# A change to a kernel

A Trainium2 kernel in raw Bass. Each change is traced through the code before it is run; then its result is given, and at the end why.

## The inputs

From the reference program:

~~~python
kernel_name = 'mk_lm_tower_d4_tok_ids512_r4_7ccc0a'
~~~

The reference program's inputs, by name, type and shape:

~~~text
x: int32 [8, 512]
L0_tok_conv_w: float32 [128, 8000, 3]
L0_attn_W_q: float32 [128, 128]
L0_attn_W_k: float32 [128, 128]
L0_attn_W_v: float32 [512, 128]
L0_attn_W_out: float32 [128, 512]
L0_ffn_gfc1_w: float32 [128, 128]
L0_ffn_gfc1_b: float32 [128]
L0_ffn_gfc2_w: float32 [8, 128]
L0_ffn_gfc2_b: float32 [8]
L0_ffn_W1: float32 [512, 128]
L0_ffn_b1: float32 [512]
L0_ffn_W2: float32 [128, 512]
L0_ffn_b2: float32 [128]
L0_ffn_ln_g: float32 [128]
L0_ffn_ln_b: float32 [128]
L0_ffn_tv_W1: float32 [8, 512, 128]
L0_ffn_tv_b1: float32 [8, 512]
L0_ffn_tv_W2: float32 [8, 128, 512]
L0_ffn_tv_b2: float32 [8, 128]
L0_ffn_tv_ln_g: float32 [8, 128]
L0_ffn_tv_ln_b: float32 [8, 128]
L1_attn_W_Q: float32 [128, 128]
L1_attn_W_K: float32 [128, 128]
L1_attn_W_V: float32 [128, 128]
L1_attn_W_G: float32 [128, 128]
L1_attn_W_O: float32 [128, 128]
L1_attn_gn_weight: float32 [128]
L1_attn_gn_bias: float32 [128]
L1_ffn_gate_weight: float32 [1, 128, 8]
L1_ffn_experts: float32 [8, 128, 128]
L2_attn_Wx: float32 [128, 64]
L2_attn_Wt: float32 [128, 64]
L2_attn_bt: float32 [64]
L2_attn_Wa: float32 [64, 1]
L2_attn_ba: float32 [1]
L2_ffn_router_w: float32 [8, 128]
L2_ffn_w_gate: float32 [8, 128, 256]
L2_ffn_w_up: float32 [8, 128, 256]
L2_ffn_w_down: float32 [8, 256, 128]
L3_attn_W: float32 [384, 128]
L3_attn_b: float32 [384]
L3_ffn_gate_w: float32 [64, 128]
L3_ffn_w1: float32 [64, 128, 64]
L3_ffn_w3: float32 [64, 128, 64]
L3_ffn_w2: float32 [64, 64, 128]
L3_ffn_sw1: float32 [128, 128]
L3_ffn_sw3: float32 [128, 128]
L3_ffn_sw2: float32 [128, 128]
~~~

## The kernel

This version passes the check below. Parts that the changes do not touch are left out, as marked.

~~~python
import numpy as np
import concourse.bass as bass
from concourse import mybir
from contextlib import ExitStack
F32 = mybir.dt.float32
I32 = mybir.dt.int32
U32 = mybir.dt.uint32
ALU = mybir.AluOpType
ACT = mybir.ActivationFunctionType
AX = mybir.AxisListType
P = 128
B, T, D = 8, 512, 128
NC_ = T // P
NT = B * NC_
# ... lines 15 to 18 left out
PAIRS = B // 2
LN_EPS = 1e-5
CE, CH, CAP = 64, 64, 256
ROUTE_SCALE = 2.5
# ... lines 23 to 29 left out
    def sb(self, name, shape, dtype=F32):
        return self.enter_context(self.nc.sbuf_tensor(name, shape, dtype))
# ... lines 32 to 35 left out
class Signal:
    def __init__(self, ctx, nc, name, per=0):
        self.sem = ctx.semaphore(name)
        self.per = per
    def at(self, i, k):
        return i * self.per + k
# ... lines 42 to 65 left out
        self.ctx, self.nc, self.dram = ctx, nc, dram
        self.h_more = self.sb("h", [P, NT + 2 * NC_, D])
        self.h = self.h_more[:, 0:NT, :]
        self.bank = [ctx.enter_context(nc.psum_tensor(f"bank{n}", [P, T], F32)) for n in range(8)]
        self.w = {}
        self.loaded = {}
        self.load_log = []
    def sb(self, name, shape, dtype=F32):
        return self.ctx.enter_context(self.nc.sbuf_tensor(name, shape, dtype))
    def load(self, layer, name):
        src = self.dram[name]
        self.load_log.append(name)
        t = layer.enter_context(self.nc.sbuf_tensor(f"w_{name}_{len(self.load_log)}", list(src.shape), src.dtype))
        s = layer.semaphore(f"loaded_{name}_{len(self.load_log)}")
        self.w[name] = t
        self.loaded[name] = s
        return t, s, src
# ... lines 83 to 89 left out
    ids = m.sb("ids", [P, NT], I32)
# ... lines 91 to 93 left out
        def _(sp):
            for _, t, s, src in loads + rest:
                sp.dma_start(t[:, :], src).then_inc(s, 16)
            sp.wait_ge(gathered[B - 1].sem, 16 * NC_)
            sp.dma_start(m.queues[0:CE * CAP, :].rearrange("(n p r) d -> p n (r d)", p=P, r=4),
                         m.zeros[:, :].rearrange("p (o x) -> p o x", o=1).broadcast_to([P, CE * CAP // T, T])).then_inc(m.queues_zero, 16)
        @block.gpsimd
        def _(pool):
            pool.dma_start(ids[:, :], m.dram["ids"]).then_inc(ids_in.sem, 16)
            pool.wait_ge(ids_in.sem, 16)
            for n in range(NT):
                pool.indirect_dma_start(
                    out=rows[:, n, :], out_offset=None, in_=m.dram["table"],
                    in_offset=bass.IndirectOffsetOnAxis(ap=ids[:, n:n + 1].bitcast(U32), axis=0),
                ).then_inc(gathered[n // NC_].sem, 16)
# ... lines 109 to 122 left out
                nc.tensor.matmul(out[:, :, :], w["ident"][:, :], g[:, :, D:2 * D], start=False, stop=False)
# ... lines 124 to 127 left out
        def _(dve):
            for b in range(B):
                dve.wait_ge(summed.sem, b + 1)
                nc.vector.tensor_copy(m.h[:, b * NC_:(b + 1) * NC_, :],
                                      m.bank[b % 4][:, :].rearrange("p (c d) -> p c d", c=NC_)).then_inc(copied.sem, 1)
# ... lines 133 to 135 left out
    def __init__(self, ctx, nc, m, tag, slots=(0, 1), tiles=NC_):
        self.nc, self.m, self.tiles = nc, m, tiles
        self.slots = slots
# ... lines 139 to 141 left out
        self.root = Signal(ctx, nc, tag + "_norm_root", n)
        self.ready = Signal(ctx, nc, tag + "_norm_ready", n)
    def vector_stats(self, dve, i, src):
        nc, m = self.nc, self.m
        for k, s in enumerate(self.slots):
            for c in range(self.tiles):
                last = nc.vector.bn_stats(m.nstat[s][:, c, :], part(src[k], c))
            last.then_inc(self.step.sem, 1)
# ... lines 150 to 160 left out
    def vector_scale(self, dve, i, src, out):
        nc, m = self.nc, self.m
        for k, s in enumerate(self.slots):
            dve.wait_ge(self.root.sem, self.root.at(i, k + 1))
            for c in range(self.tiles):
                last = nc.vector.tensor_scalar(out[k][:, c, :], part(src[k], c), m.nmv[s][:, c, 0:1],
                                               m.nrstd[s][:, c:c + 1], ALU.subtract, ALU.mult)
            last.then_inc(self.ready.sem, 1)
    def pair(self, i):
        return [self.m.h_more[:, bass.ds((2 * i + s) * NC_, NC_), :] for s in range(2)]
    def vector(self, dve, i, src, out):
        self.vector_stats(dve, i, src)
        self.vector_aggr(dve, i)
        self.vector_scale(dve, i, src, out)
    def gpsimd(self, pool, i):
        for k, s in enumerate(self.slots):
            pool.wait_ge(self.var.sem, self.var.at(i, k + 1))
            self.nc.gpsimd.tensor_tensor(self.m.nrstd[s][:, 0:self.tiles], self.m.nrstd[s][:, 0:self.tiles], self.m.minus_half[:, 0:self.tiles],
                                         ALU.pow).then_inc(self.root.sem, 1)
def linear_attention(ctx, nc, m):
    S = range(2)
    sig = lambda name, per: Signal(ctx, nc, "la_" + name, per)
    norm = Norm(ctx, nc, m, "la")
    xt_ps, xt_sb = sig("xt_ps", 2), sig("xt_sb", 2)
# ... lines 185 to 190 left out
    sc_ps, a_sb = sig("sc_ps", 16), sig("a_sb", 16)
    av_ps, ot_sb = sig("av_ps", 8), sig("ot_sb", 8)
    y_ps, h_sb = sig("y_ps", 2), sig("h_sb", 2)
    NS = NC_ - 1
    XN, XT = m.XN, m.XT
    QT, KT, EX = m.t512a, m.t512b, m.t512c
    KM, A, V, KTOK, ST, OT = m.KM, m.A, m.V, m.KTOK, m.ST, m.OT
# ... lines 198 to 218 left out
                    nc.vector.tensor_tensor_scan(EX[s][:, 0, :], w["ones"][:, :], KT[s][:, :], 0.0, ALU.mult, ALU.add).then_inc(z_step.sem, 1)
# ... lines 220 to 252 left out
        def _(pool):
            norm.gpsimd(pool, 0)
            with pool.Fori(0, PAIRS) as i:
                norm.gpsimd(pool, i + 1)
# ... lines 257 to 291 left out
                        last = nc.tensor.transpose(m.bank[4 * s][:, c * P:(c + 1) * P], XN[s][:, c, :], w["ident"][:, :])
# ... lines 293 to 307 left out
                        last = nc.tensor.transpose(m.bank[4 * s + 1][:, c * P:(c + 1) * P], KT[s][:, c * P:(c + 1) * P], w["ident"][:, :])
# ... lines 309 to 368 left out
    S = range(2)
    sig = lambda name, per: Signal(ctx, nc, "mf_" + name, per)
# ... lines 371 to 373 left out
    late = [(n, *m.load(ctx, n)) for n in ("gfc1", "gfc1_b", "gfc2_rep", "gfc2_b", "task_b1", "b1", "ln_coef", "ln_rows",
                                            "task_b2", "gate_row", "gate_pad")]
# ... lines 376 to 389 left out
    norm, norm2 = Norm(ctx, nc, m, "mf"), Norm(ctx, nc, m, "mf2")
    xt_ps, xt_sb, gh_ps, gh_sb = sig("xt_ps", 2), sig("xt_sb", 2), sig("gh_ps", 2), sig("gh_sb", 2)
    gate_ps, gate_sb, small_ps, small_sb = sig("gate_ps", 0), sig("gate_sb", 0), sig("small_ps", 0), sig("small_sb", 0)
    gs_sb, xn_kept = sig("gs_sb", 2), sig("xn_kept", 32)
    XN = m.XN
    m1_ps, m1_sb, m2_ps, m2_sb = sig("m1_ps", 2), sig("m1_sb", 2), sig("m2_ps", 2), sig("m2_sb", 2)
    f_ps, f_sb, o_ps, r_sb, sc_sb, hb_sb, h_sb = (sig("f_ps", 8), sig("f_sb", 8), sig("o_ps", 2), sig("r_sb", 2), sig("sc_sb", 2),
                                                  sig("hb_sb", 2), sig("h_sb", 2))
    over = lambda v, n=NC_: v.rearrange("p (o t) -> p o t", o=1).broadcast_to([P, n, v.shape[-1]])
    with nc.Block() as block:
        @block.sync
        def _(sp):
            for _, t, sem, src in late:
                sp.dma_start(t[:, :], src).then_inc(sem, 16)
            sp.dma_start(W1, m.dram["W1"]).then_inc(w1_in, 16)
            sp.dma_start(W2, m.dram["W2"]).then_inc(w2_in, 16)
            with sp.Fori(0, PAIRS) as i:
                for s in S:
                    sp.wait_ge(norm.ready.sem, norm.ready.at(i, s + 1))
                    sp.dma_start(m.XNA[:, bass.ds((2 * i + s) * NC_, NC_), :], XN[s][:, :, :]).then_inc(xn_kept.sem, 16)
# ... lines 410 to 436 left out
                    nc.vector.tensor_scalar(gb2[s][:, :], w["ones"][:, 0:P], grow[:, bass.ds(2 * i + s, 1)], w["gate_row"][:, 1:2],
                                            ALU.mult, ALU.add).then_inc(gs_sb.sem, 1)
# ... lines 439 to 467 left out
        def _(pool):
            norm.gpsimd(pool, 0)
            with pool.Fori(0, PAIRS) as i:
                norm.gpsimd(pool, i + 1)
            pool.wait_ge(small_sb.sem, 2)
            with pool.Fori(0, PAIRS) as i:
                for s in S:
                    hs = m.h[:, bass.ds((2 * i + s) * NC_, NC_), :]
                    nc.gpsimd.tensor_tensor(hs, hs, over(lngb[:, D:2 * D]), ALU.add).then_inc(hb_sb.sem, 1)
                norm2.gpsimd(pool, i)
# ... lines 478 to 504 left out
                        last = nc.tensor.transpose(m.bank[4 * s][:, c * P:(c + 1) * P], XN[s][:, c, :], w["ident"][:, :])
# ... lines 506 to 551 left out
def retention(ctx, nc, m):
    S = range(2)
    sig = lambda name, per: Signal(ctx, nc, "re_" + name, per)
    w = m.w
    late = [(n, *m.load(ctx, n)) for n in ("r_wvt", "center", "r_wq", "r_wk", "r_wg", "r_wo", "gn", "decay_q0", "decay_q1", "decay_k")]
    XN, XT, KT, KTOK = m.XN, m.XT, m.t512b, m.KTOK
    G, TH = [m.t512c[s][:, 0, :] for s in S], [m.t512c[s][:, 1, :] for s in S]
    A = [m.big[:, s * 8 * T:(s + 1) * 8 * T].rearrange("p (u c a t) -> p u c a t", u=8, c=2, a=2) for s in S]
    VP = [[m.big[:, (16 + 2 * s + par) * T:(17 + 2 * s + par) * T].rearrange("p (c n) -> p c n", c=NC_) for par in range(2)] for s in S]
    V = [m.big[:, (20 + s) * T:(21 + s) * T].rearrange("p (c n) -> p c n", c=NC_) for s in S]
    Y, SQ = [m.big[:, (22 + s) * T:(23 + s) * T] for s in S], [m.ST[s][:, 1, :] for s in S]
    ST = [m.ST[s][:, 0, :] for s in S]
# ... lines 564 to 568 left out
    norm = Norm(ctx, nc, m, "re")
    wv_ps, wv_sb, zeroed = sig("wv_ps", 0), sig("wv_sb", 0), sig("zeroed", 0)
    xt_ps, xt_sb, q_ps, q_sb, k_ps, k_sb = sig("xt_ps", 2), sig("xt_sb", 2), sig("q_ps", 2), sig("q_sb", 2), sig("k_ps", 2), sig("k_sb", 2)
    g_ps, g_sb, v_ps, v_sb, kt_ps, kt_sb = sig("g_ps", 2), sig("g_sb", 2), sig("v_ps", 2), sig("v_sb", 2), sig("kt_ps", 2), sig("kt_sb", 2)
    st_ps, st_sb, sc_ps, a_sb, av_ps = sig("st_ps", 6), sig("st_sb", 6), sig("sc_ps", 8), sig("a_sb", 16), sig("av_ps", 2)
    sq_sb, y_sb, var_ps, var_sb, root, rstd, wide_ps = (sig("sq_sb", 2), sig("y_sb", 2), sig("var_ps", 2), sig("var_sb", 2), sig("root", 1),
                                                        sig("rstd", 1), sig("wide_ps", 2))
    spread = sig("spread", 2)
    gn_sb, sum_sb, th_sb, z_sb, y_ps, h_sb = sig("gn_sb", 2), sig("sum_sb", 2), sig("th_sb", 2), sig("z_sb", 2), sig("y_ps", 2), sig("h_sb", 2)
    NS = NC_ - 1
    QB, KB, TB, OB = m.bank[0:2], m.bank[2:4], m.bank[6:8], m.bank[4:6]
# ... lines 580 to 584 left out
        def _(sp):
            for _, t, sem, src in late:
                sp.dma_start(t[:, :], src).then_inc(sem, 16)
        @block.gpsimd
        def _(pool):
            for s in S:
                for par in range(2):
                    nc.gpsimd.memset(VP[s][par][:, :, :], 0.0).then_inc(zeroed.sem, 1)
            pool.wait_ge(zeroed.sem, 4)
            for i in range(PAIRS):
                norm.gpsimd(pool, i)
# ... lines 596 to 709 left out
                        last = nc.tensor.transpose(TB[s][:, c * P:(c + 1) * P], XN[s][:, c, :], w["ident"][:, :])
# ... lines 711 to 725 left out
                        last = nc.tensor.transpose(KB[s][:, c * P:(c + 1) * P], KT[s][:, c * P:(c + 1) * P], w["ident"][:, :])
# ... lines 727 to 785 left out
                        last = nc.tensor.matmul(OB[s][:, c * P:(c + 1) * P], SQ[s][:, c * P:(c + 1) * P], w["ident"][:, :], start=True, stop=True)
# ... lines 787 to 817 left out
def balanced_experts(ctx, nc, m):
    S = range(2)
    E, M, ITERS = 8, T // 8, 8
    BE = B * E
    sig = lambda name, per: Signal(ctx, nc, "be_" + name, per)
    w = m.w
    late = [(n, *m.load(ctx, n)) for n in ("gate_w", "experts", "later_expert")]
    XN, XT, XTA = m.XN, m.XT, m.XTA
    G = m.big[:, 0:NC_ * BE]
# ... lines 827 to 838 left out
    norm = Norm(ctx, nc, m, "be")
    xt_ps, xt_sb, xt_kept, lg_ps, lg_sb = sig("xt_ps", 2), sig("xt_sb", 2), sig("xt_kept", 32), sig("lg_ps", 2), sig("lg_sb", 2)
# ... lines 841 to 846 left out
    y_ps, yw_sb, yr_sb, h_sb = sig("y_ps", 8), sig("yw_sb", 8), sig("yr_sb", 8), sig("h_sb", 2)
    with nc.Block() as block:
# ... lines 849 to 866 left out
        def _(dve):
# ... lines 868 to 880 left out
            nc.vector.tensor_copy(colsum[:, :], m.w["ones"][:, 0:BE]).then_inc(lg_sb.sem, 1)
# ... lines 882 to 897 left out
            def link(ins):
                chain[0] += 1
                ins.then_inc(pick.sem, 1)
                dve.wait_ge(pick.sem, chain[0])
# ... lines 902 to 915 left out
            link(nc.vector.tensor_tensor_scan(PRE[0:BE, :], w["ones"][0:BE, :], EQ[0:BE, :], 0.0, ALU.mult, ALU.add))
# ... lines 917 to 925 left out
            with dve.Fori(0, PAIRS) as i:
                hs = [m.h[:, bass.ds((2 * i + s) * NC_, NC_), :] for s in S]
# ... lines 928 to 947 left out
        def _(pool):
            norm.gpsimd(pool, 0)
            with pool.Fori(0, PAIRS) as i:
                norm.gpsimd(pool, i + 1)
# ... lines 952 to 1016 left out
class Top2:
# ... lines 1018 to 1027 left out
    def vector(self, dve, i, values):
        nc, E, rows = self.nc, self.E, self.rows
        over = lambda v: v.rearrange("p (n o) -> p n o", o=1).broadcast_to([P, rows, E])
        n = [0]
        def link(ins):
            n[0] += 1
            ins.then_inc(self.step.sem, 1)
            dve.wait_ge(self.step.sem, self.step.at(i, n[0]))
# ... lines 1036 to 1045 left out
def attention_and_experts(ctx, nc, m):
    S = range(2)
    U, GQ, CG = 64, 64, 4
# ... lines 1049 to 1053 left out
    late = [(n, *m.load(ctx, n)) for n in ("a_wx", "a_wt", "a_bt", "a_wa", "a_ba", "router", "ramp")]
    XN, XT = m.XN, m.XT
# ... lines 1056 to 1061 left out
    EX = [m.t512a[g] for g in range(2)]
# ... lines 1063 to 1066 left out
    xt_ps, xt_sb, kq_ps, kq_sb, xa_kept = sig("xt_ps", 2), sig("xt_sb", 2), sig("kq_ps", 2), sig("kq_sb", 2), sig("xa_kept", 32)
# ... lines 1068 to 1071 left out
    E, H = 8, 256
    HB = H // P
    UNITS = [(e, s) for e in range(E) for s in S]
    NU = len(UNITS)
# ... lines 1076 to 1087 left out
    TH = lambda u: m.ST[0][:, u // 2 % 2, half(u)]
# ... lines 1089 to 1093 left out
    top = Top2(ctx, nc, m, "rf", 2, E)
    x_ps, x_sb, lg_ps, lg_sb = sig("xt_ps", 1), sig("xt_sb", 1), sig("lg_ps", 1), sig("lg_sb", 1)
    wstep, e2_in, e2_sb, w_sb = sig("wstep", 4), sig("e2_in", 1), sig("e2_sb", 1), sig("w_sb", 1)
    gu_ps, th_sb, a1_sb, ac_sb = sig("gu_ps", NU), sig("th_sb", NU), sig("a1_sb", NU), sig("ac_sb", NU)
    at_ps, at_sb, dn, y_ps, h_sb = sig("at_ps", NU // 2), sig("at_sb", NU // 2), sig("dn", NU // 2), sig("y_ps", 1), sig("h_sb", 1)
    zeroed = sig("zeroed", 0)
    GU = lambda u: m.bank[3 + u % 3]
    TR, OUT = m.bank[6], m.bank[7][:, 0:2 * D]
# ... lines 1102 to 1109 left out
    COUNT = PAIRS * NC_
# ... lines 1111 to 1114 left out
    with nc.Block() as block:
        @block.sync
        def _(sp):
            for _, t, sem, src in late:
                sp.dma_start(t[:, :], src).then_inc(sem, 16)
            sp.wait_ge(ones_in.sem, 1)
            with sp.Fori(0, PAIRS) as i:
                for s in S:
                    sp.wait_ge(norm.ready.sem, norm.ready.at(i, s + 1))
                    sp.dma_start(XA[:, bass.ds((2 * i + s) * NC_, NC_), 0:D], XN[s][:, :, :]).then_inc(xa_kept.sem, 16)
            sp.dma_start(wgu[:, :, :].rearrange("p e n -> p (e n)"), m.dram["wgu"]).then_inc(wgu_in, 16)
            sp.dma_start(wd[:, :, :, :].rearrange("p e a d -> p (e a d)"), m.dram["wdown"]).then_inc(wd_in, 16)
        @block.gpsimd
        def _(pool):
            nc.gpsimd.memset(XA[:, :, D:D + 1], 1.0).then_inc(ones_in.sem, 1)
            nc.gpsimd.memset(zero[:, :], 0.0).then_inc(zeroed.sem, 1)
            norm.gpsimd(pool, 0)
            with pool.Fori(0, PAIRS) as i:
                norm.gpsimd(pool, i + 1)
            with pool.Fori(0, COUNT) as n:
                norm2.gpsimd(pool, n)
        @block.vector
        def _(dve):
# ... lines 1138 to 1160 left out
            def route(j, tile, step):
# ... lines 1162 to 1176 left out
                if step == SHARES:
# ... lines 1178 to 1184 left out
                    over = lambda v: v.rearrange("p (n o) -> p n o", o=1).broadcast_to([P, 2, E])
# ... lines 1186 to 1400 left out
def batch_attention(ctx, nc, m):
# ... lines 1402 to 1404 left out
    late = [(n, *m.load(ctx, n)) for n in ("b_w", "b_b", "b_col", "first_row", "head_win")]
    L = B
# ... lines 1407 to 1409 left out
    V = [m.big[:, o + n * L * D:o + (n + 1) * L * D] for n in range(2)]
    QT, KT = m.big[:, o + 2 * L * D:o + 3 * L * D], m.big[:, o + 3 * L * D:o + 4 * L * D]
    QK = [m.KM[l // 4][:, 2 * (l % 4):2 * (l % 4) + 2, :].rearrange("p a t -> p (a t)") for l in range(L)]
    SC, MK, EX, SH = m.t512a[0][:, :], m.t512a[1][:, :], m.t512b[0][:, :], m.t512b[1][:, :]
    slot = lambda l: 2 * (l % 4) + l // 4
    mx = ctx.sb("ba_mx", [P, L * NH])
    some = ctx.sb("ba_some", [P, L * NH])
    XN, XT = m.XN, m.XT
    TURN = [m.bank[0], m.bank[1]]
    QP, KP, VP = [m.bank[2], m.bank[3]], [m.bank[0], m.bank[1]], [m.bank[2], m.bank[3]]
    SP, SPT, OUT = m.bank[4], m.bank[5], [m.bank[6], m.bank[7]]
    norm = Norm(ctx, nc, m, "ba")
    xt_ps, xt_sb, q_ps, q_sb, k_ps, k_sb, v_ps, v_sb = (sig(n, 2) for n in ("xt_ps", "xt_sb", "q_ps", "q_sb", "k_ps", "k_sb", "v_ps", "v_sb"))
    qk, sc_ps, sh_sb, sct_ps, st, ex_in, ex_sb = sig("qk", L), sig("sc_ps", 2), sig("sh_sb", 1), sig("sct_ps", 1), sig("st", 8), sig("ex_in", 1), sig("ex_sb", 1)
    pv, sum_ps, h_sb = sig("pv", L), sig("sum_ps", 2), sig("h_sb", 2)
# ... lines 1425 to 1431 left out
    with nc.Block() as block:
        @block.sync
        def _(sp):
            for _, t, s, src in late:
                sp.dma_start(t[:, :], src).then_inc(s, 16)
        @block.gpsimd
        def _(pool):
            for c in range(NC_):
                norm.gpsimd(pool, c)
        @block.vector
        def _(dve):
# ... lines 1443 to 1449 left out
            for c in range(NC_):
# ... lines 1451 to 1468 left out
                def link(ins):
                    n[0] += 1
                    ins.then_inc(st.sem, 1)
                    dve.wait_ge(st.sem, st.at(c, n[0]))
# ... lines 1473 to 1518 left out
        def _(pe):
            for name in ("b_w", "first_row", "b_b", "head_win"):
                pe.wait_ge(m.loaded[name], 16)
            def project(c):
# ... lines 1523 to 1529 left out
                for s in S:
# ... lines 1531 to 1533 left out
                    nc.tensor.matmul(QP[s][:, :], w["b_w"][:, 0:D], XT[s][:, :], start=True, stop=True).then_inc(q_ps.sem, 1)
                for s in S:
                    nc.tensor.matmul(KP[s][:, :], w["b_w"][:, D:2 * D], XT[s][:, :], start=True, stop=True).then_inc(k_ps.sem, 1)
# ... lines 1537 to 1546 left out
            for c in range(NC_):
# ... lines 1548 to 1566 left out
                for half in S:
                    pe.wait_ge(pv.sem, pv.at(c, 4 * half + 4))
                    if c:
                        pe.wait_ge(h_sb.sem, h_sb.at(c - 1, half + 1))
# ... lines 1571 to 1575 left out
def capacity_mixture(ctx, nc, m):
    m.w13 = ctx.sb("w13", [P, CE, 2 * CH])
    m.w13_in, m.w2_in = ctx.semaphore("loaded_w13"), ctx.semaphore("loaded_w2")
    m.w2 = m.big[:, NT * D:NT * D + CE // 2 * 2 * D].rearrange("p (q n) -> p q n", n=2 * D)
    m.place = ctx.sb("place", [P, PAIRS, 4 * NC_])
    m.share = ctx.sb("share", [P, PAIRS, 4 * NC_])
    capacity_routing(ctx, nc, m)
    capacity_experts(ctx, nc, m)
    capacity_combine(ctx, nc, m)
def capacity_routing(ctx, nc, m):
# ... lines 1586 to 1612 stand in the diff
            for _, t, sem, src in late:
# ... lines 1614 to 1631 stand in the diff
                        for k in range(2):
# ... lines 1633 to 1743 stand in the diff
    S = range(2)
    sig = lambda name, per: Signal(ctx, nc, "ce_" + name, per)
    w = m.w
    w13, w2 = m.w13, m.w2
    QC = CAP // P
    X = [m.KM[0][:, u, :] for u in range(UN)]
    Y = [m.KM[1][:, u, :] for u in range(UN)]
    XT = [m.XT[s] for s in S]
    TH = [m.t512a[s] for s in S]
# ... lines 1753 to 1756 left out
    x_free, xt_ps, xt_sb, gu_ps, th_sb, a_sb = (sig(n, UN) for n in ("x_free", "xt_ps", "xt_sb", "gu_ps", "th_sb", "a_sb"))
    aa_sb, at_ps, at_sb, y_ps, y_sb = (sig(n, UN) for n in ("aa_sb", "at_ps", "at_sb", "y_ps", "y_sb"))
# ... lines 1759 to 1768 left out
    with nc.Block() as block:
        @block.sync
        def _(sp):
            with sp.Fori(0, NI) as i:
                for u in range(UN):
                    sp.wait_ge(x_free.sem, x_free.at(i, u + 1))
                    sp.dma_start(nd(X[u]), rows(m.queues, i * UN + u)).then_inc(x_in[u].sem, 16)
# ... lines 1776 to 1791 left out
        def _(dve):
            with dve.Fori(0, NI) as i:
                def last_part(u):
                    dve.wait_ge(y_ps.sem, y_ps.at(i, u + 1))
# ... lines 1796 to 1813 left out
        def _(act):
            with act.Fori(0, NI) as i:
                for u in range(UN + 2):
# ... lines 1817 to 1821 left out
                    if 1 <= u <= UN:
# ... lines 1823 to 1826 left out
                        nc.scalar.activation(TH[v % 2][:, 0:2 * QC * CH].rearrange("p (a f) -> p a f", f=CH),
                                             GU(v)[:, :].rearrange("p (a f) -> p a f", f=2 * CH)[:, :, 0:CH], ACT.Tanh, scale=0.5).then_inc(th_sb.sem, 1)
                    if 2 <= u:
                        v = u - 2
                        act.wait_ge(at_ps.sem, at_ps.at(i, v + 1))
                        if v >= ROOM:
                            act.wait_ge(y_ps.sem, y_ps.at(i, v - ROOM + 1))
                        nc.scalar.copy(AT[v % 2], AP_(v)[:, 0:QC * P]).then_inc(at_sb.sem, 1)
                act.wait_ge(y_ps.sem, y_ps.at(i, UN))
        @block.tensor
        def _(pe):
            pe.wait_ge(m.w13_in, 16)
            pe.wait_ge(m.w2_in, 16)
            with pe.Fori(0, NI) as i:
                for u in range(UN + 3):
                    if u < UN:
                        pe.wait_ge(x_in[u].sem, x_in[u].at(i, 16))
                        if u >= ROOM:
                            pe.wait_ge(xt_sb.sem, xt_sb.at(i, u - ROOM + 1))
                        for n in range(2 * QC):
                            last = nc.tensor.transpose(XP(u)[:, n * P:(n + 1) * P], X[u][:, n * P:(n + 1) * P], w["ident"][:, :])
                        last.then_inc(xt_ps.sem, 1)
                    if 1 <= u <= UN:
                        v = u - 1
                        pe.wait_ge(xt_sb.sem, xt_sb.at(i, v + 1))
# ... lines 1852 to 1869 left out
                    if 3 <= u:
                        v = u - 3
                        pe.wait_ge(at_sb.sem, at_sb.at(i, v + 1))
                        if v >= ROOM:
                            pe.wait_ge(y_sb.sem, y_sb.at(i, v - ROOM + 1))
                        wp = w2[:, bass.ds(i * UN + v, 1), :].rearrange("p o n -> p (o n)")
                        for c in range(QC):
                            last = nc.tensor.matmul(YP(v)[:, c * 2 * D:(c + 1) * 2 * D], AT[v % 2][:, c * P:(c + 1) * P], wp, start=True, stop=True)
                        last.then_inc(y_ps.sem, 1)
# ... lines 1879 to 1890 stand in the diff
            for b in range(B):
                sp.wait_ge(summed.sem, b + 1)
                sp.dma_start(m.out[b, :, :].rearrange("(c p) d -> p c d", p=P), m.h[:, b * NC_:(b + 1) * NC_, :]).then_inc(stored.sem, 16)
            sp.wait_ge(stored.sem, 16 * B)
        @block.gpsimd
        def _(pool):
            pool.wait_ge(idx_sb.sem, 1)
# ... lines 1898 to 1915 stand in the diff
                        last = nc.vector.scalar_tensor_tensor(h, Y[b % 4][:, k, c, :], m.share[:, b // 2, q:q + 1], h, ALU.mult, ALU.add)
# ... lines 1917 to 1928 stand in the diff
    m.XT = [m.sb(f"XT{s}", [P, T]) for s in range(2)]
    m.t512a = [m.sb(f"t512a{s}", [P, T]) for s in range(2)]
    m.t512b = [m.sb(f"t512b{s}", [P, T]) for s in range(2)]
    m.t512c = [m.sb(f"t512c{s}", [P, 2, T]) for s in range(2)]
    m.KM = [m.sb(f"KM{s}", [P, NH, T]) for s in range(2)]
    m.A = [m.big[:, s * 4 * T:(s + 1) * 4 * T].rearrange("p (a c t) -> p a c t", a=4, c=NC_) for s in range(2)]
# ... lines 1935 to 1942 left out
def build(nc, dram, out, upto=None):
    whole = Layer(nc)
    with whole:
# ... lines 1946 to 1951 left out
        m.queues_zero = whole.semaphore("queues_zero")
# ... lines 1953 to 1955 left out
            def _(pool):
                nc.gpsimd.memset(m.minus_half[:, :], -0.5)
                nc.gpsimd.memset(m.zeros[:, :], 0.0)
                nc.gpsimd.memset(m.h_more[:, NT:NT + 2 * NC_, :], 0.0)
# ... lines 1960 to 1967 left out
                def _(sp):
                    sp.dma_start(out.rearrange("b (c p) d -> p (b c) d", p=P), m.h[:, :, :]).then_inc(stored, 16)
                    sp.wait_ge(stored, 16)
LAYERS = [token_conv, linear_attention, modulated_ffn, retention, balanced_experts, attention_and_experts,
          batch_attention, capacity_mixture]
def laid_out(inputs):
    a = {k: np.asarray(v) for k, v in inputs.items()}
    row = lambda x: np.ascontiguousarray(x)
# ... lines 1976 to 1982 left out
    E, R = 8, 16
# ... lines 1984 to 2025 left out
    out["ramp"] = row(np.tile(np.arange(64, 0, -1, dtype=np.float32), (P, 1)))
    out["wgu"] = row(np.concatenate([a["L2_ffn_w_gate"], a["L2_ffn_w_up"]], axis=2).transpose(1, 0, 2).reshape(P, -1))
    out["wdown"] = row(a["L2_ffn_w_down"].reshape(8, 2, P, D).transpose(2, 0, 1, 3).reshape(P, -1))
    qkv = lambda x: x.reshape((NH, 3, DH) + x.shape[1:]).swapaxes(0, 1).reshape(x.shape)
    out["b_w"] = row(qkv(a["L3_attn_W"]).T)
    out["b_b"] = row(np.tile(qkv(a["L3_attn_b"])[2 * D:], (P, 1)))
    out["b_col"] = row(qkv(a["L3_attn_b"]).reshape(3, P).T)
# ... lines 2033 to 2038 stand in the diff
        out[n] = row(a["L3_ffn_" + n])
    out["w13"] = row(np.concatenate([a["L3_ffn_w1"], a["L3_ffn_w3"]], axis=2).transpose(1, 0, 2).reshape(P, -1))
    w2 = a["L3_ffn_w2"].reshape(CE // 2, 2, CH, D)
    pairs = np.zeros((2, CH, CE // 2, 2, D), w2.dtype)
    for e in range(2):
        pairs[e, :, :, e] = w2[:, e].transpose(1, 0, 2)
# ... lines 2045 to 2058 left out
~~~

## The check

Each version is built for the chip and then run in the instruction-level simulator with its race detector on. The run must end, and the outputs must be finite and agree with the reference within bounds. A version can fail by a data race, a semaphore race, a deadlock, NaN or inf, wrong values, a read of memory that it has not written, or a refusal by the build. The simulator fills memory that was never written with NaN and refuses most reads of bytes that still belong to an earlier tile.

## Change 1, to the kernel above

~~~diff
--- before.py
+++ after.py
@@ -1586,27 +1586,30 @@
     S = range(2)
     sig = lambda name, per: Signal(ctx, nc, "cr_" + name, per)
     w = m.w
-    late = [(n, *m.load(ctx, n)) for n in ("c_gate", "ramp", "earlier", "spare", "sw1", "sw3", "sw2")]
+    late = [(n, *m.load(ctx, n)) for n in ("c_gate", "iota", "earlier", "spare", "sw1", "sw3", "sw2")]
     R8 = 2 * NC_
-    XN, XT = m.XN, m.XT
-    sc = ctx.sb("cr_sc", [P, R8, CE])
-    M = ctx.sb("cr_m", [P, R8, CE])
-    CU = ctx.sb("cr_cu", [P, R8 + 1, CE])
-    base = ctx.sb("cr_base", [P, CE])
-    pos, val, slot, alt = (ctx.sb("cr_" + n, [P, 2, R8]) for n in ("pos", "val", "slot", "alt"))
+    R9 = R8 + 1
+    XNA = m.big[:, 0:NT * D].rearrange("p (n d) -> p n d", d=D)
+    XT = [m.XT, m.t512a]
+    area = [m.KM[s][:, :, :].rearrange("p a t -> p (a t)") for s in S]
+    ne = lambda v: v.rearrange("p (n e) -> p n e", e=CE)
+    en = lambda v: v.rearrange("p (e n) -> p e n", n=R9)
+    SC = [area[0][:, p * T:(p + 1) * T] for p in S]
+    OH = [ne(area[0][:, (2 + k) * T:(3 + k) * T]) for k in S]
+    M, INCL, KEEP = (area[1][:, n * CE * R9:(n + 1) * CE * R9] for n in range(3))
+    v8 = ctx.sb("cr_v8", [P, R8, 8])
+    i8 = ctx.sb("cr_i8", [P, R8, 8], U32)
+    ids, pos, val, slot, alt, part_of = (ctx.sb("cr_" + n, [P, 2, R8]) for n in ("ids", "pos", "val", "slot", "alt", "part"))
     sidx = ctx.sb("cr_sidx", [P, PAIRS, 2 * R8], I32)
-    XNA = m.big[:, 0:NT * D].rearrange("p (n d) -> p n d", d=D)
     vsum = ctx.sb("cr_vsum", [P, R8])
-    SG = [m.t512a[s] for s in S]
-    norm = Norm(ctx, nc, m, "cr")
-    top = Top2(ctx, nc, m, "cr", R8, CE)
-    xt_ps, xt_sb, lg_ps, ex_sb, one = sig("xt_ps", 2), sig("xt_sb", 2), sig("lg_ps", 1), sig("ex_sb", 1), sig("one", 2)
-    g_ps, u_ps, th_sb, a_sb, y_ps, h_sb = sig("g_ps", 2), sig("u_ps", 2), sig("th_sb", 2), sig("a_sb", 4), sig("y_ps", 2), sig("h_sb", 2)
-    cu, cu_sb, pos_ps, pst, idx_sb, kept, scattered = sig("cu", R8 + 2), sig("cu_sb", 1), sig("pos_ps", 1), sig("pst", 13), sig("idx_sb", 1), sig("kept", 2), sig("scattered", 0)
-    based, xn_kept = sig("based", 0), sig("xn_kept", 32)
-    G = lambda s: m.bank[2 + 4 * s]
-    U = lambda s: m.bank[3 + 4 * s]
-    OUT = lambda s: m.bank[4 * s]
+    norms = [Norm(ctx, nc, m, f"cr{p}", slots=(2 * p, 2 * p + 1)) for p in S]
+    B_STEPS, C_STEPS = 8, 14
+    xt_ps, xt_sb, lg_ps, sc_sb = sig("xt_ps", 2), sig("xt_sb", 2), sig("lg_ps", 1), sig("sc_sb", 1)
+    bst, cst, cu_sb, pos_ps, idx_sb, kept = sig("bst", B_STEPS), sig("cst", C_STEPS), sig("cu_sb", 1), sig("pos_ps", 1), sig("idx_sb", 1), sig("kept", 2)
+    scattered, keep_in = sig("scattered", 0), sig("keep_in", 0)
+    TB = lambda i, s: m.bank[2 * (i % 2) + s]
+    LG, COUNT = (lambda i: m.bank[4 + i % 2]), (lambda i: m.bank[6 + i % 2])
+    tiles = lambda i, s: XNA[:, (2 * i + s) * NC_:(2 * i + s + 1) * NC_, :]
     with nc.Block() as block:
         @block.sync
         def _(sp):
@@ -1614,18 +1617,10 @@
                 sp.dma_start(t[:, :], src).then_inc(sem, 16)
             sp.dma_start(m.w13[:, :, :].rearrange("p e n -> p (e n)"), m.dram["w13"]).then_inc(m.w13_in, 16)
             sp.dma_start(m.w2.rearrange("p q n -> p (q n)"), m.dram["w2_pairs"]).then_inc(m.w2_in, 16)
-            with sp.Fori(0, PAIRS) as i:
-                for s in S:
-                    sp.wait_ge(norm.ready.sem, norm.ready.at(i, s + 1))
-                    sp.dma_start(XNA[:, bass.ds((2 * i + s) * NC_, NC_), :], XN[s][:, :, :]).then_inc(xn_kept.sem, 16)
         @block.gpsimd
         def _(pool):
-            nc.gpsimd.memset(base[:, :], 0.0).then_inc(based.sem, 1)
-            pool.wait_ge(m.queues_zero, 16)
-            norm.gpsimd(pool, 0)
-            for i in range(PAIRS):
-                norm.gpsimd(pool, i + 1)
-                pool.wait_ge(xn_kept.sem, 32 * (i + 1))
+            def scatter(i):
+                pool.wait_ge(norms[i % 2].ready.sem, norms[i % 2].ready.at(i // 2, 2))
                 pool.wait_ge(idx_sb.sem, i + 1)
                 for s in S:
                     for c in range(NC_):
@@ -1633,111 +1628,140 @@
                             q = k * R8 + s * NC_ + c
                             pool.indirect_dma_start(
                                 out=m.queues, out_offset=bass.IndirectOffsetOnAxis(ap=sidx[:, i, q:q + 1].bitcast(U32), axis=0),
-                                in_=XNA[:, (2 * i + s) * NC_ + c, :], in_offset=None).then_inc(scattered.sem, 16)
+                                in_=tiles(i, s)[:, c, :], in_offset=None).then_inc(scattered.sem, 16)
+            root = lambda i: norms[i % 2].gpsimd(pool, i // 2)
+            nc.gpsimd.memset(KEEP, 1.0).then_inc(keep_in.sem, 1)
+            pool.wait_ge(keep_in.sem, 1)
+            nc.gpsimd.memset(en(KEEP)[:, :, 0:1], 0.0).then_inc(keep_in.sem, 1)
+            root(0)
+            root(1)
+            pool.wait_ge(m.queues_zero, 16)
+            for i in range(PAIRS):
+                if i + 2 < PAIRS:
+                    root(i + 2)
+                scatter(i)
             pool.wait_ge(scattered.sem, 16 * 2 * NT)
         @block.vector
         def _(dve):
-            dve.wait_ge(based.sem, 1)
-            for n in ("ramp", "spare"):
-                dve.wait_ge(m.loaded[n], 16)
-            norm.vector(dve, 0, norm.pair(0), XN)
-            with dve.Fori(0, PAIRS) as i:
-                hs = norm.pair(i)
-                flat = lambda v: v.rearrange("p n e -> p (n e)")
-                dve.wait_ge(ex_sb.sem, ex_sb.at(i, 1))
-                nc.vector.tensor_scalar(flat(sc[:, :, :]), flat(sc[:, :, :]), 1.0, None, ALU.add).then_inc(one.sem, 1)
-                dve.wait_ge(one.sem, one.at(i, 1))
-                nc.vector.reciprocal(flat(sc[:, :, :]), flat(sc[:, :, :])).then_inc(one.sem, 1)
-                dve.wait_ge(one.sem, one.at(i, 2))
-                top.vector(dve, i, sc[:, :, :])
-                nc.vector.tensor_copy(CU[:, 0, :], base[:, :]).then_inc(cu.sem, 1)
-                nc.vector.tensor_tensor(M[:, :, :], top.oh[0][:, :, :], top.oh[1][:, :, :], ALU.add).then_inc(cu.sem, 1)
-                for n in range(R8):
-                    dve.wait_ge(cu.sem, cu.at(i, n + 2))
-                    last = nc.vector.tensor_tensor(CU[:, n + 1, :] if n + 1 < R8 else base[:, :], CU[:, n, :], M[:, n, :], ALU.add)
-                    last.then_inc(cu.sem, 1)
-                dve.wait_ge(cu.sem, cu.at(i, R8 + 2))
-                nc.vector.tensor_tensor(vsum[:, :], top.v[:, 0, :], top.v[:, 1, :], ALU.add).then_inc(cu_sb.sem, 1)
-                for s in S:
-                    dve.wait_ge(th_sb.sem, th_sb.at(i, s + 1))
-                    nc.vector.scalar_tensor_tensor(SG[s][:, :], SG[s][:, :], 1.0, G(s)[:, :], ALU.add, ALU.mult).then_inc(a_sb.sem, 1)
-                for s in S:
-                    dve.wait_ge(a_sb.sem, a_sb.at(i, s + 1))
-                    dve.wait_ge(u_ps.sem, u_ps.at(i, s + 1))
-                    nc.vector.tensor_tensor(SG[s][:, :], SG[s][:, :], U(s)[:, :], ALU.mult).then_inc(a_sb.sem, 1)
+            def stats(i):
+                norms[i % 2].vector_stats(dve, i // 2, norms[i % 2].pair(i))
+                norms[i % 2].vector_aggr(dve, i // 2)
+            def scale(i):
+                norms[i % 2].vector_scale(dve, i // 2, norms[i % 2].pair(i), [tiles(i, s) for s in S])
+            def choose(i):
                 n = [0]
                 def link(ins):
                     n[0] += 1
-                    ins.then_inc(pst.sem, 1)
-                    dve.wait_ge(pst.sem, pst.at(i, n[0]))
-                norm.vector_stats(dve, i + 1, norm.pair(i + 1))
-                norm.vector_aggr(dve, i + 1)
-                dve.wait_ge(pos_ps.sem, pos_ps.at(i, 1))
-                count = m.bank[5][:, :].rearrange("p (n e) -> p n e", e=CE)
+                    ins.then_inc(bst.sem, 1)
+                    dve.wait_ge(bst.sem, bst.at(i, n[0]))
+                sc = ne(SC[i % 2])
+                over = lambda v: v.rearrange("p (n o) -> p n o", o=1).broadcast_to([P, R8, CE])
+                iota = w["iota"][:, :].rearrange("p (o e) -> p o e", o=1).broadcast_to([P, R8, CE])
+                dve.wait_ge(sc_sb.sem, i + 1)
+                for t in range(R8):
+                    last = nc.vector.max(v8[:, t, :], sc[:, t, :])
+                link(last)
+                for t in range(R8):
+                    last = nc.vector.max_index(i8[:, t, :], v8[:, t, :], sc[:, t, :])
+                link(last)
+                link(nc.vector.tensor_copy(ids[:, :, :].rearrange("p k n -> p n k"), i8[:, :, 0:2]))
                 for k in range(2):
-                    link(nc.vector.tensor_tensor(top.oh[k][:, :, :], top.oh[k][:, :, :], count, ALU.mult))
-                    link(nc.vector.tensor_reduce(pos[:, k, :], top.oh[k][:, :, :], AX.X, ALU.add))
+                    last = nc.vector.tensor_tensor(OH[k], iota, over(ids[:, k, :]), ALU.is_equal)
+                link(last)
+                if i:
+                    link(nc.vector.tensor_copy(en(M)[:, :, 0], en(INCL)[:, :, R8]))
+                else:
+                    link(nc.vector.memset(en(M)[:, :, 0], 0.0))
+                link(nc.vector.tensor_tensor(en(M)[:, :, 1:R9].rearrange("p e n -> p n e"), OH[0], OH[1], ALU.add))
+                nc.vector.tensor_tensor_scan(INCL, KEEP, M, 0.0, ALU.mult, ALU.add).then_inc(cu_sb.sem, 1)
+                link(nc.vector.tensor_tensor(vsum[:, :], v8[:, :, 0], v8[:, :, 1], ALU.add))
+                link(nc.vector.tensor_scalar(vsum[:, :], vsum[:, :], 1e-20, None, ALU.add))
+                assert n[0] == B_STEPS
+            def place(i):
+                n = [0]
+                def link(ins):
+                    n[0] += 1
+                    ins.then_inc(cst.sem, 1)
+                    dve.wait_ge(cst.sem, cst.at(i, n[0]))
+                kn = lambda v: v.rearrange("p o (k n) -> p (o k) n", k=2)
+                spare = w["spare"][:, i * 2 * R8:(i + 1) * 2 * R8].rearrange("p (k n) -> p k n", k=2)
+                dve.wait_ge(pos_ps.sem, i + 1)
+                count = ne(COUNT(i)[:, :])
+                for k in range(2):
+                    link(nc.vector.tensor_tensor(OH[k], OH[k], count, ALU.mult))
+                for k in range(2):
+                    link(nc.vector.tensor_reduce(pos[:, k, :], OH[k], AX.X, ALU.add))
+                link(nc.vector.scalar_tensor_tensor(slot[:, :, :], ids[:, :, :], float(CAP), pos[:, :, :], ALU.mult, ALU.add))
                 link(nc.vector.tensor_scalar(val[:, :, :], pos[:, :, :], float(CAP), None, ALU.is_lt))
-                link(nc.vector.tensor_scalar(slot[:, :, :], top.r[:, :, :], -float(CAP), float(CE * CAP), ALU.mult, ALU.add))
-                link(nc.vector.tensor_tensor(slot[:, :, :], slot[:, :, :], pos[:, :, :], ALU.add))
-                link(nc.vector.tensor_tensor(alt[:, :, :], slot[:, :, :], w["spare"][:, bass.ds(i * (2 * R8), 2 * R8)].rearrange("p (k n) -> p k n", k=2), ALU.subtract))
+                link(nc.vector.tensor_tensor(alt[:, :, :], slot[:, :, :], spare, ALU.subtract))
                 link(nc.vector.tensor_tensor(alt[:, :, :], alt[:, :, :], val[:, :, :], ALU.mult))
-                link(nc.vector.tensor_tensor(alt[:, :, :], alt[:, :, :], w["spare"][:, bass.ds(i * (2 * R8), 2 * R8)].rearrange("p (k n) -> p k n", k=2), ALU.add))
-                nc.vector.tensor_copy(sidx[:, bass.ds(i, 1), :].rearrange("p o (k n) -> p (o k) n", k=2), alt[:, :, :]).then_inc(idx_sb.sem, 1)
-                link(nc.vector.tensor_scalar(vsum[:, :], vsum[:, :], 1e-20, None, ALU.add))
+                link(nc.vector.tensor_tensor(alt[:, :, :], alt[:, :, :], spare, ALU.add))
+                nc.vector.tensor_copy(kn(sidx[:, i:i + 1, :]), alt[:, :, :]).then_inc(idx_sb.sem, 1)
                 link(nc.vector.reciprocal(vsum[:, :], vsum[:, :]))
-                link(nc.vector.scalar_tensor_tensor(top.v[:, :, :], top.v[:, :, :], ROUTE_SCALE, val[:, :, :], ALU.mult, ALU.mult))
-                nc.vector.tensor_tensor(m.place[:, bass.ds(i, 1), :].rearrange("p o (k n) -> p (o k) n", k=2), slot[:, :, :], val[:, :, :], ALU.mult).then_inc(kept.sem, 1)
-                nc.vector.tensor_tensor(m.share[:, bass.ds(i, 1), :].rearrange("p o (k n) -> p (o k) n", k=2), top.v[:, :, :],
-                                        vsum[:, :].rearrange("p (o n) -> p o n", o=1).broadcast_to([P, 2, R8]), ALU.mult).then_inc(kept.sem, 1)
-                dve.wait_ge(xn_kept.sem, xn_kept.at(i, 32))
-                norm.vector_scale(dve, i + 1, norm.pair(i + 1), XN)
-                for s in S:
-                    dve.wait_ge(y_ps.sem, y_ps.at(i, s + 1))
-                    nc.vector.scalar_tensor_tensor(hs[s], OUT(s)[:, :].rearrange("p (c d) -> p c d", c=NC_), 0.5, hs[s], ALU.mult, ALU.add).then_inc(h_sb.sem, 1)
-                dve.wait_ge(h_sb.sem, h_sb.at(i, 2))
-                dve.wait_ge(kept.sem, kept.at(i, 2))
-                dve.wait_ge(idx_sb.sem, idx_sb.at(i, 1))
+                link(nc.vector.scalar_tensor_tensor(part_of[:, :, :], v8[:, :, 0:2].rearrange("p n k -> p k n"), ROUTE_SCALE, val[:, :, :], ALU.mult, ALU.mult))
+                nc.vector.tensor_tensor(kn(m.place[:, i:i + 1, :]), slot[:, :, :], val[:, :, :], ALU.mult).then_inc(kept.sem, 1)
+                link(nc.vector.tensor_tensor(kn(m.share[:, i:i + 1, :]), part_of[:, :, :],
+                                             vsum[:, :].rearrange("p (o n) -> p o n", o=1).broadcast_to([P, 2, R8]), ALU.mult))
+                dve.wait_ge(kept.sem, i + 1)
+                dve.wait_ge(idx_sb.sem, i + 1)
+            for n in ("iota", "spare"):
+                dve.wait_ge(m.loaded[n], 16)
+            dve.wait_ge(keep_in.sem, 2)
+            stats(0)
+            scale(0)
+            stats(1)
+            scale(1)
+            stats(2)
+            for i in range(PAIRS):
+                choose(i)
+                if i + 2 < PAIRS:
+                    scale(i + 2)
+                if i + 3 < PAIRS:
+                    stats(i + 3)
+                place(i)
         @block.scalar
         def _(act):
-            with act.Fori(0, PAIRS) as i:
+            for i in range(PAIRS):
                 for s in S:
                     act.wait_ge(xt_ps.sem, xt_ps.at(i, s + 1))
-                    nc.scalar.copy(XT[s][:, :], m.bank[4 * s][:, :]).then_inc(xt_sb.sem, 1)
-                act.wait_ge(lg_ps.sem, lg_ps.at(i, 1))
-                nc.scalar.activation(sc[:, :, :].rearrange("p n e -> p (n e)"), m.bank[1][:, :], ACT.Exp, scale=-1.0).then_inc(ex_sb.sem, 1)
-                for s in S:
-                    act.wait_ge(g_ps.sem, g_ps.at(i, s + 1))
-                    nc.scalar.activation(SG[s][:, :], G(s)[:, :], ACT.Tanh, scale=0.5).then_inc(th_sb.sem, 1)
+                    if i >= 2:
+                        act.wait_ge(lg_ps.sem, i - 1)
+                    nc.scalar.copy(XT[i % 2][s][:, :], TB(i, s)[:, :]).then_inc(xt_sb.sem, 1)
+                act.wait_ge(lg_ps.sem, i + 1)
+                if i >= 2:
+                    act.wait_ge(cu_sb.sem, i - 1)
+                nc.scalar.activation(SC[i % 2], LG(i)[:, :], ACT.Sigmoid).then_inc(sc_sb.sem, 1)
         @block.tensor
         def _(pe):
-            for name in ("c_gate", "earlier", "sw1", "sw3", "sw2"):
-                pe.wait_ge(m.loaded[name], 16)
-            with pe.Fori(0, PAIRS) as i:
-                for s in S:
-                    pe.wait_ge(norm.ready.sem, norm.ready.at(i, s + 1))
+            def gate(i):
+                for s in S:
+                    pe.wait_ge(norms[i % 2].ready.sem, norms[i % 2].ready.at(i // 2, s + 1))
+                    if i >= 2:
+                        pe.wait_ge(xt_sb.sem, xt_sb.at(i - 2, s + 1))
                     for c in range(NC_):
-                        last = nc.tensor.transpose(m.bank[4 * s][:, c * P:(c + 1) * P], XN[s][:, c, :], w["ident"][:, :])
+                        last = nc.tensor.transpose(TB(i, s)[:, c * P:(c + 1) * P], tiles(i, s)[:, c, :], w["ident"][:, :])
                     last.then_inc(xt_ps.sem, 1)
                 for s in S:
                     pe.wait_ge(xt_sb.sem, xt_sb.at(i, s + 1))
+                    if i >= 2:
+                        pe.wait_ge(sc_sb.sem, i - 1)
                     for c in range(NC_):
                         n = s * NC_ + c
-                        last = nc.tensor.matmul(m.bank[1][:, n * CE:(n + 1) * CE], XT[s][:, c * P:(c + 1) * P], w["c_gate"][:, :], start=True, stop=True)
+                        last = nc.tensor.matmul(LG(i)[:, n * CE:(n + 1) * CE], XT[i % 2][s][:, c * P:(c + 1) * P], w["c_gate"][:, :], start=True, stop=True)
                 last.then_inc(lg_ps.sem, 1)
-                for s in S:
-                    nc.tensor.matmul(G(s)[:, :], w["sw1"][:, :], XT[s][:, :], start=True, stop=True).then_inc(g_ps.sem, 1)
-                    nc.tensor.matmul(U(s)[:, :], w["sw3"][:, :], XT[s][:, :], start=True, stop=True).then_inc(u_ps.sem, 1)
-                pe.wait_ge(cu_sb.sem, cu_sb.at(i, 1))
-                flat = lambda v: v.rearrange("p n e -> p (n e)")
-                nc.tensor.matmul(m.bank[5][:, :], w["earlier"][:, :], flat(M[:, :, :]), start=True, stop=False)
-                nc.tensor.matmul(m.bank[5][:, :], w["ones"][:, 0:P], flat(CU[:, 0:R8, :]), start=False, stop=True).then_inc(pos_ps.sem, 1)
-                for s in S:
-                    pe.wait_ge(a_sb.sem, a_sb.at(i, s + 3))
-                    for c in range(NC_):
-                        last = nc.tensor.matmul(OUT(s)[:, c * P:(c + 1) * P], SG[s][:, c * P:(c + 1) * P], w["sw2"][:, :], start=True, stop=True)
-                    last.then_inc(y_ps.sem, 1)
-                pe.wait_ge(h_sb.sem, h_sb.at(i, 2))
+            for name in ("c_gate", "earlier"):
+                pe.wait_ge(m.loaded[name], 16)
+            gate(0)
+            gate(1)
+            for i in range(PAIRS):
+                pe.wait_ge(cu_sb.sem, i + 1)
+                if i >= 2:
+                    pe.wait_ge(cst.sem, cst.at(i - 2, 2))
+                count = ne(COUNT(i)[:, :])
+                nc.tensor.matmul(count, w["earlier"][:, :], en(M)[:, :, 1:R9].rearrange("p e n -> p n e"), start=True, stop=False)
+                nc.tensor.matmul(count, w["ones"][:, 0:P], en(INCL)[:, :, 0:R8].rearrange("p e n -> p n e"), start=False, stop=True).then_inc(pos_ps.sem, 1)
+                if i + 2 < PAIRS:
+                    gate(i + 2)
 def capacity_experts(ctx, nc, m):
     UN = 8
     NI = CE // 2 // UN
@@ -1879,12 +1903,17 @@
                 pe.wait_ge(y_sb.sem, y_sb.at(i, UN))
 def capacity_combine(ctx, nc, m):
     R8 = 2 * NC_
-    sig = lambda name: Signal(ctx, nc, "cc_" + name)
+    sig = lambda name, per=0: Signal(ctx, nc, "cc_" + name, per)
+    w = m.w
     idx = ctx.sb("cc_idx", [P, PAIRS, 2 * R8], I32)
     Y = [m.KM[b // 2 % 2][:, 4 * (b % 2):4 * (b % 2) + 2, :].rearrange("p k (c d) -> p k c d", c=NC_) for b in range(4)]
+    XNA = m.big[:, 0:NT * D].rearrange("p (n d) -> p n d", d=D)
+    XT, SG = m.XT, [m.t512a[s][:, :] for s in range(2)]
+    TB, G, U, OUT = ((lambda b, n=n: m.bank[2 * n + b % 2]) for n in range(4))
     idx_sb, summed, first = sig("idx_sb"), sig("summed"), sig("first")
-    got = [sig(f"got{b}") for b in range(B)]
+    got = [[sig(f"got{b}_{k}") for k in range(2)] for b in range(B)]
     stored = sig("stored")
+    xt_ps, xt_sb, g_ps, u_ps, th_sb, a1_sb, a_sb, y_ps, h_sb = (sig(n) for n in ("xt_ps", "xt_sb", "g_ps", "u_ps", "th_sb", "a1_sb", "a_sb", "y_ps", "h_sb"))
     with nc.Block() as block:
         @block.sync
         def _(sp):
@@ -1898,18 +1927,28 @@
             for b in range(B):
                 if b >= 4:
                     pool.wait_ge(summed.sem, b - 3)
-                for c in range(NC_):
-                    for k in range(2):
+                for k in range(2):
+                    for c in range(NC_):
                         q = k * R8 + b % 2 * NC_ + c
                         pool.indirect_dma_start(
                             out=Y[b % 4][:, k, c, :], out_offset=None, in_=m.results,
-                            in_offset=bass.IndirectOffsetOnAxis(ap=idx[:, b // 2, q:q + 1].bitcast(U32), axis=0)).then_inc(got[b].sem, 16)
+                            in_offset=bass.IndirectOffsetOnAxis(ap=idx[:, b // 2, q:q + 1].bitcast(U32), axis=0)).then_inc(got[b][k].sem, 16)
         @block.vector
         def _(dve):
-            nc.vector.tensor_copy(idx[:, :, :], m.place[:, :, :]).then_inc(idx_sb.sem, 1)
-            for b in range(B):
-                dve.wait_ge(got[b].sem, 16 * 2 * NC_)
+            def shared_products(b):
+                dve.wait_ge(th_sb.sem, b + 1)
+                nc.vector.scalar_tensor_tensor(SG[b % 2], SG[b % 2], 1.0, G(b)[:, :], ALU.add, ALU.mult).then_inc(a1_sb.sem, 1)
+                dve.wait_ge(a1_sb.sem, b + 1)
+                dve.wait_ge(u_ps.sem, b + 1)
+                nc.vector.tensor_tensor(SG[b % 2], SG[b % 2], U(b)[:, :], ALU.mult).then_inc(a_sb.sem, 1)
+            def shared_sum(b):
+                dve.wait_ge(y_ps.sem, b + 1)
+                h = m.h[:, b * NC_:(b + 1) * NC_, :]
+                nc.vector.scalar_tensor_tensor(h, OUT(b)[:, :].rearrange("p (c d) -> p c d", c=NC_), 0.5, h, ALU.mult, ALU.add).then_inc(h_sb.sem, 1)
+            def routed_sum(b):
+                dve.wait_ge(h_sb.sem, b + 1)
                 for k in range(2):
+                    dve.wait_ge(got[b][k].sem, 16 * NC_)
                     for c in range(NC_):
                         q = k * R8 + b % 2 * NC_ + c
                         h = m.h[:, b * NC_ + c, :]
@@ -1917,12 +1956,57 @@
                     last.then_inc((summed if k else first).sem, 1)
                     if k == 0:
                         dve.wait_ge(first.sem, b + 1)
+            nc.vector.tensor_copy(idx[:, :, :], m.place[:, :, :]).then_inc(idx_sb.sem, 1)
+            shared_products(0)
+            for b in range(B):
+                if b + 1 < B:
+                    shared_products(b + 1)
+                shared_sum(b)
+                routed_sum(b)
+        @block.scalar
+        def _(act):
+            def gate(b):
+                act.wait_ge(g_ps.sem, b + 1)
+                nc.scalar.activation(SG[b % 2], G(b)[:, :], ACT.Tanh, scale=0.5).then_inc(th_sb.sem, 1)
+            for b in range(B + 1):
+                if b < B:
+                    act.wait_ge(xt_ps.sem, b + 1)
+                    if b >= 2:
+                        act.wait_ge(u_ps.sem, b - 1)
+                    nc.scalar.copy(XT[b % 2][:, :], TB(b)[:, :]).then_inc(xt_sb.sem, 1)
+                if b >= 1:
+                    if b >= 3:
+                        act.wait_ge(y_ps.sem, b - 2)
+                    gate(b - 1)
+        @block.tensor
+        def _(pe):
+            for b in range(B + 1):
+                if b < B:
+                    if b >= 2:
+                        pe.wait_ge(xt_sb.sem, b - 1)
+                    for c in range(NC_):
+                        last = nc.tensor.transpose(TB(b)[:, c * P:(c + 1) * P], XNA[:, b * NC_ + c, :], w["ident"][:, :])
+                    last.then_inc(xt_ps.sem, 1)
+                if b >= 1:
+                    v = b - 1
+                    pe.wait_ge(a_sb.sem, v + 1)
+                    if v >= 2:
+                        pe.wait_ge(h_sb.sem, v - 1)
+                    for c in range(NC_):
+                        last = nc.tensor.matmul(OUT(v)[:, c * P:(c + 1) * P], SG[v % 2][:, c * P:(c + 1) * P], w["sw2"][:, :], start=True, stop=True)
+                    last.then_inc(y_ps.sem, 1)
+                if b < B:
+                    pe.wait_ge(xt_sb.sem, b + 1)
+                    if b >= 2:
+                        pe.wait_ge(a_sb.sem, b - 1)
+                    nc.tensor.matmul(G(b)[:, :], w["sw1"][:, :], XT[b % 2][:, :], start=True, stop=True).then_inc(g_ps.sem, 1)
+                    nc.tensor.matmul(U(b)[:, :], w["sw3"][:, :], XT[b % 2][:, :], start=True, stop=True).then_inc(u_ps.sem, 1)
 def workspace(m):
     m.big = m.sb("big", [P, 12288 + 0])
-    m.nstat = [m.sb(f"nstat{s}", [P, NC_, 6]) for s in range(2)]
-    m.nmv = [m.sb(f"nmv{s}", [P, NC_, 2]) for s in range(2)]
-    m.nrstd = [m.sb(f"nrstd{s}", [P, NC_]) for s in range(2)]
-    m.fence = m.sb("fence", [P, 2])
+    m.nstat = [m.sb(f"nstat{s}", [P, NC_, 6]) for s in range(4)]
+    m.nmv = [m.sb(f"nmv{s}", [P, NC_, 2]) for s in range(4)]
+    m.nrstd = [m.sb(f"nrstd{s}", [P, NC_]) for s in range(4)]
+    m.fence = m.sb("fence", [P, 4])
     m.pool_fence = m.sb("pool_fence", [P, 2])
     m.minus_half = m.sb("minus_half", [P, 64])
     m.XN = [m.sb(f"XN{s}", [P, NC_, D]) for s in range(2)]
@@ -2033,6 +2117,7 @@
     out["first_row"] = np.repeat((p == 0).astype(np.float32)[:, None], P, axis=1)
     out["head_win"] = np.concatenate([np.zeros((P, 24)), p[:, None] // DH == np.arange(NH)[None], np.zeros((P, 24))], axis=1).astype(np.float32)
     out["c_gate"] = row(a["L3_ffn_gate_w"].T)
+    out["iota"] = row(np.tile(np.arange(CE, dtype=np.float32), (P, 1)))
     out["earlier"] = row((p[:, None] < p[None, :]).astype(np.float32))
     out["spare"] = row((CE * CAP + np.arange(2 * NT)[None, :] * P + p[:, None]).astype(np.float32))
     for n in ("sw1", "sw3", "sw2"):
~~~

### Trace

1. Hunks in order.
- Routing declarations: `late` takes "iota" for "ramp". New views sit over KM[0] and KM[1], with new tiles v8, i8, ids and part_of. Two `Norm` objects use slots (0,1) and (2,3). Signals `bst` (8 per trip) and `cst` (14 per trip) are new, and the bank maps are TB 0-3, LG 4-5, COUNT 6-7.
- Routing sync: the XN to XNA copies go.
- Routing gpsimd: KEEP memsets, `root`, and `scatter` from `tiles(i, s)`.
- Routing vector: `stats`, `scale`, `choose` and `place`, unrolled over PAIRS = 4.
- Routing scalar and tensor: unrolled, with Sigmoid; the shared expert is removed along with its waits on sw1, sw3 and sw2.
- Combine: the shared expert is added on all engines, with `got[b][k]`.
- Workspace: four nstat, nmv and nrstd, and a wider fence.
- `laid_out`: "iota".

2. Do the new views fit? KM is sliced with a second index up to 8 in `batch_attention`, so each KM holds 8 * 512 = 4096 columns. area[0] uses 4 * 512 = 2048. area[1] uses 3 * 64 * 9 = 1728. XNA is big[0:4096], and `m.w2` starts at `NT * D` = 4096 and ends at 12288. Nothing overlaps.

3. KEEP, written by Pool: `memset(KEEP, 1.0)`, then `pool.wait_ge(keep_in.sem, 1)`, then zeros at column 0 of each expert, bringing `keep_in` to 2. DVE runs `dve.wait_ge(keep_in.sem, 2)` before any scan. The initialisation is ordered.

4. Is the scan arithmetic right? State = KEEP * state + M. At n = 0, KEEP is 0, so INCL[e,0] equals the carry M[e,0]. INCL[e,n] is the carry plus tiles 0..n-1. PE adds `earlier` times M[1:9] and `ones` times INCL[0:8], which is the count of earlier tokens. The next carry is INCL[e,8]. The values are those the removed CU chain gave.

5. `choose` and `B_STEPS`. The links are: max 1, max_index 2, ids copy 3, OH 4, carry or memset 5, M sum 6, vsum 7, vsum plus 1e-20 8. The scan increments `cu_sb` instead. The total is 8, matching `assert n[0] == B_STEPS`. For i = 1 the first wait is bst.at(1,1) = 9, and the value after that instruction is 9.

6. `place` and `C_STEPS`, counted the same way, since no assert guards them.
- `link(nc.vector.tensor_tensor(OH[k], OH[k], count, ALU.mult))` over k: 1, 2.
- `link(nc.vector.tensor_reduce(pos[:, k, :], ...))` over k: 3, 4.
- slot 5, val 6, alt subtract 7, alt multiply 8, alt add 9.
- The copy into sidx goes to `idx_sb`, so it is not a link.
- The reciprocal of vsum: 10.
- part_of: 11.
- The product into `m.place` goes to `kept`, so it is not a link.
- The share product: 12.
That makes 12 increments, while `C_STEPS = 14`.

7. Could the constant be harmless? `at` returns `i * self.per + k`, and `cst` is built by `sig("cst", C_STEPS)`, so per is 14. In trip i = 0 the waits are 1..12 and the value runs 1..12, so it passes. In trip i = 1 the first multiply raises `cst` to 13, and then `dve.wait_ge(cst.sem, cst.at(1, 1))` asks for 14 + 1 = 15.

8. Does anything else raise `cst`? The only `then_inc(cst.sem, 1)` is in the `link` inside `place`. PE only waits on it, with `cst.at(i - 2, 2)`. As a cross-check against the old code: its `pst` was 13, from 4 in the k loop plus val, slot twice, alt three times, vsum add, reciprocal and top.v. The new body drops one slot instruction, moves the vsum add to `choose` and adds share as a link: 13 - 1 - 1 + 1 = 12. The count stands.

9. Is place(1) reached? DVE runs stats 0, scale 0, stats 1, scale 1 and stats 2. Pool runs root(0) and root(1), then root(2) and scatter(0). scale(2) needs root(2), which comes before scatter(0), so it proceeds. place(0) needs `pos_ps` 1: PE has `cu_sb` 1 after gate(0) and gate(1), so it issues both count matmuls. place(0) ends with `idx_sb` 1 and `kept` 1. choose(1) needs `sc_sb` 2, which ACT gives after LG(1). scale(3) needs root(3), which Pool reaches after issuing scatter(0). place(1) gets `pos_ps` 2 from PE after `cu_sb` 2. It issues the first multiply and stops at 13 of 15.

10. The effects then spread. Pool's scatter(1) waits for `idx_sb` 2, which never comes. PE's third trip waits for `cu_sb` 3, which needs choose(2). ACT can finish pair 2 and then waits in pair 3 on `cu_sb` and the later gate work. No engine can raise `cst`.

11. Any earlier race on the way? TB(0) is reused at gate(2) after `xt_sb.at(0, s + 1)`. XT[0] is rewritten at i = 2 after `lg_ps` 1. SC[0] is rewritten after `cu_sb` 1, which comes behind the linked max reads. choose(1) writes M and OH only after place(0) has waited for `pos_ps` 1, so PE's reads of M and INCL are done. COUNT uses alternate banks 6 and 7. The internals of `vector_aggr` are left out; its new slots are covered by the widened lists. Routing looks ordered up to place(1).

12. Combine, briefly. PE reads `w["sw1"]`, `w["sw3"]` and `w["sw2"]` there, but in routing PE now waits only for the loads of c_gate and earlier, and the printed combine has no wait on those three. The experts' waits on `w13_in` concern later DMAs of the same queue, and the Trainium skill's DMA page says completion is not FIFO per issuing engine. Whether these loads race is left open here; combine comes after routing, which does not finish.

13. Weighing: the `cst` shortfall is certain on every schedule and is met in the second trip of routing, before combine reads the shared-expert weights. The forecast is a hang, with DVE waiting for 15 on a semaphore that stays at 13.

Verdict before the run: it deadlocks (chance of passing: 3 in 100).

### Result

The version deadlocked.

~~~text
DeadlockException: Deadlock detected!
simulate(): machine quiescent with 17 timeline(s) still parked — deadlock:
  core 0 I-16445: parked on SemWait { wait: SyncWait { sync_type: semaphore, id: 140, ant_name: Some("cr_idx_sb"), wait_mode: sem_ge_imm, wait_value: Some(2), wait_reg: None }, receive_overhead_ns: 8 }
  core 0 I-16832: parked on SemWait { wait: SyncWait { sync_type: semaphore, id: 137, ant_name: Some("cr_cst"), wait_mode: sem_ge_imm, wait_value: Some(15), wait_reg: None }, receive_overhead_ns: 7 }
  core 0 I-17113: parked on SemWait { wait: SyncWait { sync_type: semaphore, id: 138, ant_name: Some("cr_cu_sb"), wait_mode: sem_ge_imm, wait_value: Some(3), wait_reg: None }, receive_overhead_ns: 12 }
[cut]
~~~

## Trying a fix

Step 6's count of 12 against `C_STEPS = 14` is the fault: `cr_cst` is parked at 15, and `cr_idx_sb` 2 and `cr_cu_sb` 3 follow. The printed list is cut. Step 12's missing waits for `sw1`, `sw3` and `sw2` are also supplied before combine's matmuls.

~~~diff
--- before.py
+++ after.py
@@ -1604,5 +1604,5 @@
     vsum = ctx.sb("cr_vsum", [P, R8])
     norms = [Norm(ctx, nc, m, f"cr{p}", slots=(2 * p, 2 * p + 1)) for p in S]
-    B_STEPS, C_STEPS = 8, 14
+    B_STEPS, C_STEPS = 8, 12
     xt_ps, xt_sb, lg_ps, sc_sb = sig("xt_ps", 2), sig("xt_sb", 2), sig("lg_ps", 1), sig("sc_sb", 1)
     bst, cst, cu_sb, pos_ps, idx_sb, kept = sig("bst", B_STEPS), sig("cst", C_STEPS), sig("cu_sb", 1), sig("pos_ps", 1), sig("idx_sb", 1), sig("kept", 2)
@@ -1981,4 +1981,6 @@
         @block.tensor
         def _(pe):
+            for name in ("sw1", "sw3", "sw2"):
+                pe.wait_ge(m.loaded[name], 16)
             for b in range(B + 1):
                 if b < B:
~~~

With 12 per trip, the first wait of trip 1 asks for 13, the value its own multiply gives, and PE's `cst.at(i - 2, 2)` still names both multiplies of the earlier trip. The three load waits are met by DMAs that routing already issues, so they add no cycle. The remaining risk is a fault in combine or in the left-out `vector_aggr`, neither yet exercised to the end; the printed combine order shows no cycle. Chance of passing: 84 in 100.

The patched version passed the check.

The run confirms that `C_STEPS = 12` lets the kernel end with right values; the patched version was not run on a chip. It cures the deadlock. The three load waits were not tested alone, so their need is not proven. They hold PE before its first transposes, which read none of these weights, and could stand before the `sw1` matmul. `place` still lacks an assert like the one in `choose`. The words "neither yet exercised to the end" are false for `vector_aggr` in routing: DVE calls it for all four pairs before `place(1)`, so the first run had already passed it when DVE parked at 15.

## Why change 1 failed

The rule is that a wait for a count above every increment that can come before it never ends. It follows from `Signal.at` in the code and from the deadlock message. Before the change, `pst` had a stride of 13 and 13 links a trip, so stride and count agreed. A chip would hang too (not run): the debugging page of the Trainium skill lists unsatisfiable semaphore waits as a cause of hangs.

The trace in hindsight. Step 6 decided it by recounting the links of one trip; steps 7 and 8 turned that count into a wait that no increment meets.

Step 10 is false in "waits in pair 3 on `cu_sb` and the later gate work". PE issues gate(3) in its trip i = 1, before the third trip, and scale(3) precedes place(1). ACT's pair 3 wait on `cu_sb` is `i - 1` = 2, which choose(1) meets, so ACT finishes its routing loop.

Step 1 is false in "on all engines": in combine the shared expert is added on the vector, scalar and tensor engines, and the only change on Pool is the order and the signals of the gathers.

The other numbers recount correctly. Step 11 left `vector_aggr` open because its lines are not printed.

Step 12's second doubt, no printed wait for `sw1`, `sw3` and `sw2` in routing or combine, is met in the patched version by three waits on PE. The first run stopped before combine and the second had both hunks, so neither shows whether the check would have objected without them. On a chip the completion of a DMA is known from its semaphore, so the waits are sound there.

To carry over. When a chain of waits uses a per-trip semaphore stride, count the increments of one trip and compare them with the stride; a stride that is too large passes trip 0 and hangs at the first wait of trip 1.
